# Masked softmax attention layer, then linear attention layer, both with conditioning

A Trainium2 kernel in raw Bass, and a series of changes to it. Each change is traced through the code, then its result is given.

The kernel sends 32 items through two attention layers, with hand-written instruction queues on each engine and semaphores as the only order between them. The first layer runs in `TURNS` turns of eight slots, and `stage` with `LAG_M` and `LAG_S` delays the row-maximum and score steps, so that several items are in flight. The second layer runs in rounds through `second`, of which the first two are interleaved with the last turns. Matrix products, many of them with operands split into high and low `F32R` parts, accumulate in the PSUM tensors `psT`, `psM`, `psY` and `psX`, and are read out by the scalar and vector engines, while GpSimd normalises and splits in SBUF. Setup work such as biases and conditioning borrows the same PSUM banks in the first turns, ordered by `p_pe`, `p_act`, `p_vb`, `p_ve` and `p_film`.

## The inputs

The reference program's inputs, by name, type and shape:

~~~text
x: float32 [32, 256, 256]
cond_2048: float32 [32, 512]
mask_BxS_ff1: float32 [32, 256]
mask_BxS_ik0: int32 [32, 256]
L0_cond_norm_w: float32 [256]
L0_cond_norm_b: float32 [256]
L0_cond_q_w: float32 [256, 256]
L0_cond_q_b: float32 [256]
L0_cond_k_w: float32 [256, 256]
L0_cond_k_b: float32 [256]
L0_cond_v_w: float32 [256, 256]
L0_cond_v_b: float32 [256]
L0_cond_emb_w: float32 [512, 512]
L0_cond_emb_b: float32 [512]
L0_cond_sb_norm_w: float32 [256]
L0_cond_sb_norm_b: float32 [256]
L0_cond_out_w: float32 [256, 256]
L0_cond_out_b: float32 [256]
L1_cond_norm_scale: float32 [256]
L1_cond_norm_bias: float32 [256]
L1_cond_Wq: float32 [256, 256]
L1_cond_bq: float32 [256]
L1_cond_Wk: float32 [256, 256]
L1_cond_bk: float32 [256]
L1_cond_Wv: float32 [256, 256]
L1_cond_bv: float32 [256]
L1_cond_film_emb_W: float32 [512, 512]
L1_cond_film_emb_b: float32 [512]
L1_cond_film_norm_scale: float32 [256]
L1_cond_film_norm_bias: float32 [256]
L1_cond_film_out_W: float32 [256, 256]
L1_cond_film_out_b: float32 [256]
~~~

## The kernel

This version passes the check below. Parts that the changes do not touch are left out, as marked.

~~~python
from contextlib import ExitStack
import numpy as np
import concourse.bass as bass
from concourse import mybir
F32 = mybir.dt.float32
F32R = mybir.dt.float32r
I32 = mybir.dt.int32
ALU = mybir.AluOpType
ACT = mybir.ActivationFunctionType
AX = mybir.AxisListType
B = 32
T = 256
D = 256
H = 16
DH = 16
E = 512
EPS = 1e-5
NEG = -1.0e30
RING = 4
LAG_M = 13
LAG_S = 26
LOADS = (4, 2, 2, 5)
SHIFTS, MASKS = slice(3, 128, 32), slice(7, 128, 32)
TURNS = B + 5
ROUNDS = B + 6
EARLY = {(B + 1, 6): 0, (B + 2, 4): 1}
def ok(n):
    return 0 <= n < B
def landed(n, ring, copies=1):
    return 16 * copies * (n // ring + 1)
def stage(t, i, lag):
    s = 8 * t + i - lag
    return s // 8, s % 8
def kernel_body(nc, x, cond, mask_f, mask_i, weights, emb, cols, rows, ident_d, diag_d, fill, out):
    md = nc.dram_tensor("mask_parts", (B, 2, T), F32, kind="Internal").ap()
    nd = nc.dram_tensor("key_mask", (B, T), F32, kind="Internal").ap()
    yd = nc.dram_tensor("y_normed", (B, 128, 2, D), F32, kind="Internal").ap()
    with ExitStack() as ctx:
        def sb(name, shape, dt=F32, scope=ctx):
            return scope.enter_context(nc.sbuf_tensor("sb_" + name, shape, dt))
        def sem(name):
            return ctx.enter_context(nc.semaphore(name))
        psT = [ctx.enter_context(nc.psum_tensor(f"psT{i}", [128, 1024], F32)) for i in range(2)]
        psMM = ctx.enter_context(nc.psum_tensor("psM", [128, 1024], F32))
        psM = [psMM[:, 512 * i:512 * i + 512] for i in range(2)]
        psY = ctx.enter_context(nc.psum_tensor("psY", [128, 512], F32))
        psX = ctx.enter_context(nc.psum_tensor("psX", [128, 512], F32))
# ... lines 48 to 85 left out
        FA = sb("FA", [128, 2, 2, B])
        FB = sb("FB", [128, 2, 2, B])
# ... lines 88 to 90 left out
        BD = sb("BD", [128, 4, 136])
# ... lines 92 to 97 left out
        with ExitStack() as first:
            EW = sb("EW", [128, 2, 4, 2 * D], scope=first)
        with ExitStack() as first:
            P = [sb(f"P{i}", [128, 1024], scope=first) for i in range(4)]
# ... lines 102 to 115 left out
        W = [[w[:, n, :, :] for n in range(3)] + [Wo[l][:, :, :]] for l, w in enumerate((W0, W1))]
        units = [u[:, :, :] for u in own + later + last]
        def unit():
            return units.pop(0)
# ... lines 120 to 132 left out
        R = [psT[0][:, 0:512], psT[0][:, 512:1024], psT[1][:, 0:512], psT[1][:, 512:1024],
# ... lines 134 to 172 left out
        def freed(eng, t):
            if 1 <= t <= 4:
                eng.wait_ge(s_sT, 8 * (B - 4 + t))
            if t == 4:
                eng.wait_ge(s_pv, 4 * B)
        @block.sync
        def _(sp):
            def xload(n):
                sp.dma_start(xt[n % 2][:, :, :], x[n].rearrange("(k p) d -> p k d", p=128)).then_inc(s_x[n % 2], 16)
            def filled(i):
                for w, tile in enumerate((Qs[i], Ks[i])):
                    sp.dma_start(tile[3:128:4, :, :], ones[:, w:w + 1, :].to_broadcast([32, 8, T])).then_inc(p_fill, 16)
# ... lines 185 to 226 left out
            def c_in(n):
                sp.wait_ge(s_cs, n + 1)
                sp.dma_start(Qs[n % RING][SHIFTS, :, :], ct[:, :]).then_inc(s_cin[n % 2], 16)
            def ystore(n):
                sp.wait_ge(s_y, n + 1)
                sp.dma_start(yd[n], Yn[n % 2][:, :, :]).then_inc(s_yo[n % 2], 16)
            def load(n):
                if n >= 3:
                    sp.wait_ge(e_xb, n - 2)
                sp.dma_start(xr[n % 3], x[n].rearrange("(k p) d -> p k d", p=128)).then_inc(e_xr[n % 3], 16)
            def yload(n):
                sp.wait_ge(s_yo[n % 2], landed(n, 2))
                if n >= 3:
                    sp.wait_ge(e_f0, n - 2)
                sp.dma_start(y0[n % 3], yd[n]).then_inc(e_y0[n % 3], 16)
# ... lines 242 to 255 left out
            for t in range(TURNS):
                if ok(t + 2):
                    sp.wait_ge(s_xn, t + 1)
                    xload(t + 2)
                if ok(t - 5):
# ... lines 261 to 286 left out
        def _(g):
# ... lines 288 to 291 left out
            def xnorm(n):
                g.wait_ge(s_st, 4 * n + 4)
                if n >= 1:
                    g.wait_ge(s_xn, n)
                k = slice(0, 2)
                g.tensor_scalar(ve[:, k], mv[:, k, 1], EPS, None, ALU.add).then_inc(s_rs, 1)
                g.wait_ge(s_rs, 3 * n + 1)
                g.tensor_tensor(rs[:, k], ve[:, k], ph[:, :], ALU.pow).then_inc(s_rs, 1)
                g.tensor_scalar(nm[:, k], mv[:, k, 0], -1.0, 0.0, ALU.mult, ALU.add).then_inc(s_rs, 1)
                g.wait_ge(s_rs, 3 * n + 3)
                if n >= 1:
                    g.wait_ge(s_xtr, n)
                for k in range(2):
                    ins = g.tensor_scalar(xn[:, k, :], xt[n % 2][:, k, :], nm[:, k:k + 1], rs[:, k:k + 1],
                                          ALU.add, ALU.mult)
                ins.then_inc(s_xn, 1)
            def ynorm(n):
                g.wait_ge(s_yd, 8 * n + 8)
                if n >= 1:
                    g.wait_ge(s_y, n)
                k = slice(2, 4)
                g.tensor_scalar(ve[:, k], mv[:, k, 1], EPS, None, ALU.add).then_inc(s_yr, 1)
                g.wait_ge(s_yr, 3 * n + 1)
                g.tensor_tensor(rs[:, k], ve[:, k], ph[:, :], ALU.pow).then_inc(s_yr, 1)
                g.tensor_scalar(nm[:, k], mv[:, k, 0], -1.0, 0.0, ALU.mult, ALU.add).then_inc(s_yr, 1)
                g.wait_ge(s_yr, 3 * n + 3)
                if n >= 2:
# ... lines 319 to 323 left out
            def split(n, w):
                g.wait_ge(s_qf, 2 * n + w + 1)
                g.tensor_scalar(qp[w][:, 0, :, :].bitcast(F32R), qp[w][:, 1, :, :], 1.0, 0.0, ALU.mult, ALU.add)\
                    .then_inc(s_hi, 1)
                g.wait_ge(s_hi, 2 * n + w + 1)
                g.tensor_tensor(qp[w][:, 1, :, :].bitcast(F32R), qp[w][:, 1, :, :], qp[w][:, 0, :, :], ALU.subtract)\
                    .then_inc(s_lo, 1)
            def csplit(n):
# ... lines 332 to 335 left out
                hi, lo = (cx[:, :, z, :].rearrange("p o (j k) -> p o j k", j=8) for z in range(2))
                g.tensor_scalar(hi.bitcast(F32R), c, 1.0, 0.0, ALU.mult, ALU.add).then_inc(s_cx, 1)
                g.wait_ge(s_cx, 2 * n + 1)
                g.tensor_tensor(lo.bitcast(F32R), c, hi, ALU.subtract).then_inc(s_cx, 1)
            g.wait_ge(p_pool, 3)
            xnorm(0)
# ... lines 342 to 345 left out
            def xb_(n):
                if n == 0:
                    g.wait_ge(s_ld[3], 16 * LOADS[3])
                g.wait_ge(e_xr[n % 3], landed(n, 3))
                if n >= 2:
                    g.wait_ge(e_x1, n - 1)
                g.tensor_tensor(xb[n % 2], xr[n % 3], ob0, ALU.add).then_inc(e_xb, 1)
            def rs_(n, l, used):
                k = slice(2 * l, 2 * l + 2)
                g.wait_ge(e_st[l], 4 * n + 4)
                if n >= 1:
                    g.wait_ge(used, n)
                g.tensor_scalar(ve[:, k], mv[:, k, 1], EPS, None, ALU.add).then_inc(e_rs[l], 1)
                g.wait_ge(e_rs[l], 4 * n + 1)
                g.tensor_tensor(rs[:, k], ve[:, k], ph[:, :], ALU.pow).then_inc(e_rs[l], 1)
                g.wait_ge(e_rs[l], 4 * n + 2)
                g.tensor_tensor(ve[:, k], mv[:, k, 0], rs[:, k], ALU.mult).then_inc(e_rs[l], 1)
                g.wait_ge(e_rs[l], 4 * n + 3)
                g.tensor_scalar(nm[:, k], ve[:, k], -1.0, None, ALU.mult).then_inc(e_rs[l], 1)
            def xo_(n):
                g.wait_ge(e_xn, n + 1)
                g.tensor_tensor(x1[n % 7], x1[n % 7], ob1, ALU.add).then_inc(e_xo, 1)
            def kb_(n):
                g.wait_ge(e_mk, n + 1)
                if n >= 1:
                    g.wait_ge(e_ke, n)
                g.tensor_tensor(kb[:, 0, :], kx[:, :], bq[:, 4:6], ALU.add).then_inc(e_kb, 1)
                g.wait_ge(e_kb, 2 * n + 1)
                g.tensor_tensor(kb[:, 1, :], bq[:, 4:6], kb[:, 0, :], ALU.subtract).then_inc(e_kb, 1)
            def ken_(n):
                g.wait_ge(e_kd, n + 1)
                if n >= 1:
                    g.wait_ge(e_kt, n)
                for i in range(2):
                    ins = g.tensor_scalar(ken[:, i, :], ke[:, i, :], kd2[:, i:i + 1], 1.0, ALU.mult, ALU.mult)
                ins.then_inc(e_ken, 1)
            def hl_(n):
                g.wait_ge(e_hh1, n + 1)
                if n >= 2:
                    g.wait_ge(e_o1, n - 1)
                g.tensor_tensor(hl[1][n % 2].bitcast(F32R), hb[1][n % 2], hh[1][n % 2], ALU.subtract).then_inc(e_hl1, 1)
            def qs_(n):
                g.wait_ge(e_mq, n + 1)
                q4 = tq[n % 2].rearrange("p k (h d) -> p (k h) d", d=DH)
                g.tensor_tensor(q4, q4, qm[:, :].rearrange("p (h a) -> p h a", a=1).to_broadcast([128, 2 * H, DH]),
                                ALU.add).then_inc(e_qs, 1)
# ... lines 392 to 427 left out
        def _(a):
            a.wait_ge(s_ld[0], 16 * LOADS[0])
            a.activation(ones[:, :, :].bitcast(F32R), fr[:, :, :], ACT.Identity)
            a.wait_ge(p_pe, 1)
            for k, dst in enumerate((mT, kT)):
                ins = a.activation(dst[:, :, :], psX[:, 2 * B * k:2 * B * k + 2 * B].rearrange("p (k b) -> p k b", k=2),
                                   ACT.Identity)
            ins.then_inc(p_act, 1)
            a.wait_ge(p_act, 1)
            def exps(t, i):
                n, g = stage(t, i, LAG_S)
                if ok(n):
                    G = 8 * n + g
                    a.wait_ge(s_sT, G + 1)
                    if G >= 4:
                        a.wait_ge(s_pv, (G - 4) // 2 + 1)
                    a.activation(P[G % 4][:, :], psT[G % 2][:, :], ACT.Exp).then_inc(s_ex, 1)
            def xturned(n):
                a.wait_ge(s_xtr, n + 1)
                if n >= 1:
                    a.wait_ge(s_vm, n)
                a.activation(xT[:, :, :].bitcast(F32R), psX[:, :].rearrange("p (k t) -> p k t", k=2),
                             ACT.Identity).then_inc(s_xT, 1)
            def qk(n, w):
                a.wait_ge(s_qm, 2 * n + w + 1)
                if n >= 1:
                    a.wait_ge(s_in[w][(n - 1) % RING], landed(n - 1, RING, (4, 5)[w]))
                for o in range(2):
                    ins = a.activation(qp[w][:, 1, o, :], psX[:, T * o:T * o + T], ACT.Identity,
                                       bias=bq[:, 2 * w + o:2 * w + o + 1])
                ins.then_inc(s_qf, 1)
            def vmask(n):
                a.wait_ge(s_vm, n + 1)
# ... lines 461 to 467 left out
            def cturned(n):
                a.wait_ge(s_ct, n + 1)
                if n >= 1:
                    a.wait_ge(s_cin[(n - 1) % 2], landed(n - 1, 2))
                a.activation(ct[:, :].bitcast(F32R), psY[0:64, 0:128], ACT.Identity).then_inc(s_cs, 1)
            def yturn(n, gr):
                a.wait_ge(s_pv, 4 * n + gr + 1)
                if n >= 2:
                    a.wait_ge(s_yt, 2 * n - 2)
                a.activation(yT[n % 2][:, gr, :], psY[:, 0:T], ACT.Identity).then_inc(s_ye, 1)
            def u_(n, l, src):
                a.wait_ge(e_f[l], n + 1)
# ... lines 480 to 487 left out
            def t_(n, l):
                a.wait_ge(e_u[l], n + 1)
                if n >= 2:
                    a.wait_ge(e_h[l], n - 1)
                a.activation(th[l][n % 2], ub[l][n % 2], ACT.Tanh).then_inc(e_t[l], 1)
            def xn_(n):
# ... lines 494 to 496 left out
                else:
                    a.wait_ge(s_xtr, B)
                for i in range(2):
                    ins = a.activation(xn[:, i, :], x1[n % 7][:, i, :], ACT.Identity, bias=nm[:, i:i + 1],
# ... lines 501 to 510 left out
            def xT_(n):
                a.wait_ge(e_tr, n + 1)
                if n >= 2:
                    a.wait_ge(e_q, n - 1)
                    a.wait_ge(e_k, n - 1)
                    a.wait_ge(e_v, n - 1)
                a.activation(xT1[n % 2].bitcast(F32R), r_tr, ACT.Identity).then_inc(e_xT, 1)
            def ke_(n):
                a.wait_ge(e_kb, 2 * n + 2)
# ... lines 520 to 525 left out
            def vk_(n):
                a.wait_ge(e_v, n + 1)
                if n >= 2:
                    a.wait_ge(e_kv, n - 1)
                for i in range(2):
                    ins = a.activation(vk[n % 2][:, i, :], r_v[:, i, :], ACT.Identity, scale=kT[:, i, n:n + 1])
                ins.then_inc(e_vk, 1)
            def hh_(n, l):
                a.wait_ge(e_h[l], n + 1)
                if n >= 2:
                    a.wait_ge(e_o[l], n - 1)
                a.activation(hh[l][n % 2].bitcast(F32R), hb[l][n % 2], ACT.Identity).then_inc(e_hh[l], 1)
            def qe_(n):
                a.wait_ge(e_qt, n + 1)
                if n >= 2:
                    a.wait_ge(e_y, n - 1)
                a.activation(qe[n % 2], r_qt, ACT.Exp).then_inc(e_qe, 1)
            def kn_(n):
                a.wait_ge(e_kt, n + 1)
                if n >= 2:
                    a.wait_ge(e_kv, n - 1)
                a.activation(kn[n % 2], r_kt, ACT.Identity).then_inc(e_kn, 1)
            def second(t):
                freed(a, t)
# ... lines 550 to 562 left out
                    hh_(t, 0)
                if ok(t - 2):
                    vk_(t - 2)
                if ok(t - 1):
                    xn_(t - 1)
                if ok(t - 2):
                    ke_(t - 2)
                if ok(t - 1):
                    xT_(t - 1)
                if ok(t - 5):
                    hh_(t - 5, 1)
                if ok(t - 4):
                    u_(t - 4, 1, r_f1)
            def slot(t, i):
                if (t, i) in ((0, 2), (0, 4)):
                    a.wait_ge(p_pe, 1 + i // 2)
                    a.wait_ge(s_ld[1], 16 * LOADS[1])
                    for c in range(i - 2, i):
                        ins = a.activation(bq[:, c:c + 1], psM[i // 2 - 1][:, c % 2:c % 2 + 1], ACT.Identity,
                                           bias=col[:, 0, 4 + c:5 + c])
                    ins.then_inc(p_act, 1)
                    a.wait_ge(p_act, 1 + i // 2)
                if (t, i) == (1, 2):
                    a.wait_ge(p_pe, 5)
                    a.activation(tc[:, :, :], psM[1][:, 0:4 * B].rearrange("p (k b) -> p k b", k=4), ACT.Tanh,
                                 scale=0.5).then_inc(p_act, 1)
                if (t, i) == (2, 2):
                    a.wait_ge(p_pe, 6)
                    for o in range(2):
                        a.activation(bq[:, 4 + o:5 + o], psT[0][:, 512 + o:513 + o], ACT.Identity,
                                     bias=col[:, 1, 6 + o:7 + o])
                        ins = a.activation(bq[:, 6 + o:7 + o], psT[0][:, 514 + o:515 + o], ACT.Identity,
                                           bias=col[:, 1, 16 + o:17 + o])
                    ins.then_inc(p_act, 1)
                if (t, i) == (2, 6):
                    a.wait_ge(p_pe, 7)
                    a.activation(ev[:, :, :, :], psT[0][:, 0:8 * B].rearrange("p (l o b) -> p l o b", l=2, o=4),
                                 ACT.Identity).then_inc(p_act, 1)
                if i == 0 and ok(t - 4):
                    yturn(t - 4, 1)
                if i == 1 and ok(t):
                    xturned(t)
                if i == 2 and ok(t - 4):
                    yturn(t - 4, 2)
                if i == 3 and ok(t):
                    qk(t, 0)
                if i == 4 and ok(t - 4):
                    yturn(t - 4, 3)
                if i == 5 and ok(t):
                    qk(t, 1)
                if i == 6 and ok(t - 3):
                    yturn(t - 3, 0)
                if i == 7 and ok(t - 2):
                    cturned(t - 2)
                if i == 7 and ok(t):
                    vmask(t)
                exps(t, i)
# ... lines 620 to 627 left out
        def _(v):
            def stats(n, k):
                if k == 0:
                    v.wait_ge(s_x[n % 2], landed(n, 2))
                    if n >= 1:
                        v.wait_ge(s_xn, n)
                v.bn_stats(st[:, k, :], xt[n % 2][:, k, :]).then_inc(s_st, 1)
                v.wait_ge(s_st, 4 * n + 2 * k + 1)
                v.bn_aggr(mv[:, k, :], st[:, k, :]).then_inc(s_st, 1)
            stats(0, 0)
            stats(0, 1)
            v.wait_ge(s_ld[0], 16 * LOADS[0])
            v.tensor_scalar(mr3[:, :], irow[:, :], 1, None, ALU.is_equal).then_inc(p_mneg, 1)
            v.wait_ge(p_mneg, 1)
            v.tensor_scalar(keep[:, :], mr3[:, :], -1.0, 1.0, ALU.mult, ALU.add).then_inc(p_mneg, 1)
            v.wait_ge(p_mneg, 2)
            v.tensor_scalar(mr3[:, :], mr3[:, :], NEG, None, ALU.mult).then_inc(p_mneg, 1)
            v.tensor_scalar(mr2[:, :], mrow[:, :], -1.0, 1.0, ALU.mult, ALU.add).then_inc(p_ve, 1)
            v.wait_ge(p_ve, 1)
            v.tensor_scalar(mr2[:, :], mr2[:, :], -1000000.0, None, ALU.mult).then_inc(p_ve, 1)
            v.wait_ge(p_ve, 2)
            v.tensor_copy(mp[:, 0, :].bitcast(F32R), mr2[:, :]).then_inc(p_ve, 1)
            v.wait_ge(p_ve, 3)
            v.tensor_tensor(mp[:, 1, :].bitcast(F32R), mr2[:, :], mp[:, 0, :], ALU.subtract).then_inc(p_ve, 1)
            def scaled(l, n, part):
                wh, wl, scaled_of = ((W0h, W0l, s_w0), (W1h, W1l, s_w1))[l]
# ... lines 654 to 663 left out
            def first_weight(n):
                v.wait_ge(s_lw[n], 16)
                scaled(0, n, 0)
                scaled(0, n, 1)
            def out_weight(l, part):
                if part == 0:
                    v.tensor_copy(Woh[l][:, :, :].bitcast(F32R), Wo[l][:, :, :]).then_inc(s_wo, 1)
                else:
                    v.wait_ge(s_wo, 2 * l + 1)
                    v.tensor_tensor(Wol[l][:, :, :].bitcast(F32R), Wo[l][:, :, :], Woh[l][:, :, :], ALU.subtract)\
                        .then_inc(s_wo, 1)
            v.wait_ge(s_ld[1], 16 * LOADS[1])
            first_weight(0)
            def film(step):
                if step == 0:
                    v.wait_ge(p_act, 6)
                    for l in range(2):
                        for d in range(2):
# ... lines 682 to 684 left out
                elif step < 3:
                    l = step - 1
                    for d in range(2):
                        v.tensor_scalar(FA[:, l, d, :], sc[:, l, d, :], col[:, l, 12 + d:13 + d], 0.5, ALU.mult,
                                        ALU.mult).then_inc(p_film, 1)
                        v.scalar_tensor_tensor(FB[:, l, d, :], sc[:, l, d, :], col[:, l, 14 + d:15 + d],
                                               ev[:, l, 2 + d, :], ALU.mult, ALU.add).then_inc(p_film, 1)
                else:
                    v.wait_ge(p_film, 14)
                    for l in range(2):
                        for d in range(2):
                            v.tensor_scalar(FB[:, l, d, :], FB[:, l, d, :], col[:, l, 10 + d:11 + d], 0.5, ALU.add,
                                            ALU.mult).then_inc(p_film, 1)
                    v.wait_ge(s_ld[3], 16 * LOADS[3])
                    for k in range(4):
                        v.tensor_copy(BD[:, k, 128:136], diag[:, 0:128].rearrange("p (h e) -> p h e", e=DH)[:, :, 0])\
                            .then_inc(p_film, 1)
            def reduce(n, j):
                v.wait_ge(s_sm, 8 * n + j + 1)
                if n >= 2 and j == 0:
                    v.wait_ge(s_cx, 2 * n - 2)
                v.tensor_reduce(cm[n % 2][:, 4 * j:4 * j + 4], psMM[:, :].rearrange("p (k t) -> p k t", k=4),
                                AX.X, ALU.max, negate=True).then_inc(s_mx, 1)
            def xlow(n):
                v.wait_ge(s_xT, n + 1)
                if n >= 1:
                    v.wait_ge(s_vm, n)
                v.tensor_tensor(xT2[:, :, :].bitcast(F32R), psX[:, :].rearrange("p (k t) -> p k t", k=2),
                                xT[:, :, :], ALU.subtract).then_inc(s_xl, 1)
            def divide(n, k):
                v.wait_ge(s_yt, 2 * n + k + 1)
# ... lines 716 to 720 left out
                v.tensor_tensor(yr[:, k, :].rearrange("p (h d) -> p h d", d=DH), ps[:, :, 0:16],
                                rd[:, :].rearrange("p (h a) -> p h a", a=1).to_broadcast([128, H, DH]),
                                ALU.mult).then_inc(s_yd, 1)
            def ystats(n, k):
                v.wait_ge(s_yd, 8 * n + 4 * k + 2)
                v.bn_stats(st[:, 2 + k, :], yr[:, k, :]).then_inc(s_yd, 1)
                v.wait_ge(s_yd, 8 * n + 4 * k + 3)
                v.bn_aggr(mv[:, 2 + k, :], st[:, 2 + k, :]).then_inc(s_yd, 1)
            def h_(n, l):
                v.wait_ge(e_t[l], n + 1)
                if n >= 2:
                    v.wait_ge(e_o[l], n - 1)
                v.scalar_tensor_tensor(hb[l][n % 2], th[l][n % 2], 1.0, ub[l][n % 2], ALU.add, ALU.mult)\
                    .then_inc(e_h[l], 1)
            def x1_(n):
                v.wait_ge(e_o0, n + 1)
                v.wait_ge(e_xb, n + 1)
                if n >= 7:
                    v.wait_ge(e_ob, n - 6)
                v.tensor_tensor(x1[n % 7], r_o0, xb[n % 2], ALU.add).then_inc(e_x1, 1)
            def st0_(n):
# ... lines 742 to 746 left out
                for i in range(2):
                    v.wait_ge(e_st0, 4 * n + 1 + i)
                    v.bn_aggr(mv[:, i, :], st[:, i, :]).then_inc(e_st0, 1)
            def st1_(n):
                v.wait_ge(e_yd, 2 * n + 2)
# ... lines 752 to 755 left out
                for i in range(2):
                    v.wait_ge(e_st1, 4 * n + 1 + i)
                    v.bn_aggr(mv[:, 2 + i, :], st[:, 2 + i, :]).then_inc(e_st1, 1)
            def xl_(n):
                v.wait_ge(e_xT, n + 1)
                if n >= 2:
                    v.wait_ge(e_q, n - 1)
                    v.wait_ge(e_k, n - 1)
                    v.wait_ge(e_v, n - 1)
                v.tensor_tensor(xTl[n % 2][:, :, :].bitcast(F32R), r_tr, xT1[n % 2], ALU.subtract).then_inc(e_xl, 1)
            def dk_(n):
                v.wait_ge(e_k, n + 1)
# ... lines 768 to 774 left out
            def kd_(n):
                v.wait_ge(e_ke, n + 1)
                if n >= 1:
                    v.wait_ge(e_ken, n)
                v.reciprocal(kd2[:, :], ksum[:, :]).then_inc(e_kd, 1)
# ... lines 780 to 787 left out
            def yd_(n):
                v.wait_ge(e_y, n + 1)
                if n >= 1:
                    v.wait_ge(e_yn, n)
                else:
                    v.wait_ge(s_y, B)
                ps = psT[0][:, :].rearrange("p (c w) -> p c w", c=4)
                v.reciprocal(rd2[:, :, :], ps[:, :, 128:136]).then_inc(e_yd, 1)
                v.wait_ge(e_yd, 2 * n + 1)
                v.tensor_tensor(yr[:, :, :].rearrange("p i (f h e) -> p (i f) h e", f=2, e=DH),
                                ps[:, :, 0:128].rearrange("p c (h e) -> p c h e", e=DH),
                                rd2[:, :, :].rearrange("p c (h a) -> p c h a", a=1).to_broadcast([128, 4, 8, DH]),
                                ALU.mult).then_inc(e_yd, 1)
            def hl_(n):
                v.wait_ge(e_hh0, n + 1)
                if n >= 2:
                    v.wait_ge(e_o0, n - 1)
                v.tensor_tensor(hl[0][n % 2].bitcast(F32R), hb[0][n % 2], hh[0][n % 2], ALU.subtract).then_inc(e_hl0, 1)
            def ob_(n):
                v.wait_ge(e_o1, n + 1)
                v.wait_ge(e_xo, n + 1)
                if n >= 1:
                    v.wait_ge(e_out, 16 * n)
                v.tensor_tensor(ob, r_o1, x1[n % 7], ALU.add).then_inc(e_ob, 1)
            def dq_(n):
                v.wait_ge(e_q, n + 1)
                if n >= 2:
                    v.wait_ge(e_qt, n - 1)
                v.tensor_tensor(tq[n % 2], r_q, qb1, ALU.add).then_inc(e_dq, 1)
            def mq_(n):
                v.wait_ge(e_dq, n + 1)
                if n >= 1:
                    v.wait_ge(e_qs, n)
                v.tensor_reduce(qm[:, :], tq[n % 2].rearrange("p k (h d) -> p (k h) d", d=DH), AX.X, ALU.max,
                                negate=True).then_inc(e_mq, 1)
# ... lines 823 to 832 left out
                    h_(t, 0)
                if ok(t - 2):
                    dk_(t - 2)
                    dq_(t - 2)
                    mq_(t - 2)
                if ok(t - 3):
                    bd_(t - 3)
                if ok(t):
                    hl_(t)
                if ok(t - 2):
                    kd_(t - 2)
                if ok(t - 6):
                    ob_(t - 6)
                if ok(t - 1):
                    xl_(t - 1)
                if ok(t - 3):
                    yd_(t - 3)
            def slot(t, i):
                if (t, i) == (0, 6):
                    v.wait_ge(p_pe, 4)
                    v.tensor_tensor(rb[:, 0, :], rb[:, 0, :], psY[:, 0:256], ALU.add).then_inc(p_vb, 1)
                    v.wait_ge(p_vb, 1)
                    v.tensor_copy(vbx[:, :].bitcast(F32R), rb[:, 0, :]).then_inc(p_vb, 1)
                    v.wait_ge(p_vb, 2)
                    v.tensor_tensor(vbx[64:128, :].bitcast(F32R), rb[64:128, 0, :], vbx[64:128, :], ALU.subtract)\
                        .then_inc(p_vb, 1)
                if (t, i) == (1, 2):
                    v.wait_ge(p_act, 4)
                    v.scalar_tensor_tensor(cT[:, :, :], tc[:, :, :], 1.0,
                                           psM[1][:, 0:4 * B].rearrange("p (k b) -> p k b", k=4),
                                           ALU.add, ALU.mult).then_inc(p_film, 1)
                    v.wait_ge(p_film, 1)
                    v.tensor_scalar(cT[:, :, :], cT[:, :, :], 0.5, None, ALU.mult).then_inc(p_film, 1)
                if (t, i) == (2, 2):
                    v.wait_ge(p_pe, 6)
                    v.tensor_tensor(rb[:, 2, :], rb[:, 2, :], psT[1][:, 0:256], ALU.add)
                    v.tensor_tensor(rb[:, 3, :], rb[:, 3, :], psT[1][:, 512:768], ALU.add).then_inc(p_ve, 1)
                if t == 5 and i % 2 == 1:
                    film(i // 2)
                if t in (6, 7, 8) and i in (1, 5):
                    scaled(1, t - 6, i // 4)
                if t in (9, 10) and i in (1, 5):
                    out_weight(t - 9, i // 4)
                n, j = stage(t, i, LAG_M)
                if ok(n):
                    reduce(n, j)
                if i == 0 and ok(t - 5):
                    divide(t - 5, 1)
                if i == 1 and ok(t):
                    xlow(t)
                if (t, i) == (0, 1):
                    stats(1, 0)
                    stats(1, 1)
                    first_weight(1)
                    first_weight(2)
                if i == 2 and ok(t - 5):
                    ystats(t - 5, 1)
                if i in (3, 5) and t >= 1 and ok(t + 1):
                    stats(t + 1, i // 2 - 1)
                if i == 4 and ok(t - 4):
                    divide(t - 4, 0)
                if i == 6 and ok(t - 4):
                    ystats(t - 4, 0)
            for t in range(TURNS):
                for i in range(8):
                    if (t, i) in EARLY:
                        second(EARLY[t, i])
                    slot(t, i)
            for t in range(len(EARLY), ROUNDS):
                second(t)
        @block.tensor
        def _(pe):
            def product(dst, lhs, rhs, o=None, r=None, last=True):
                def part(a, d, k):
                    return (a[:, d, :] if k is None else a[:, d, 128 * k:128 * k + 128]).bitcast(F32R)
                terms = [(a, b, d) for a, b in ((0, 1), (1, 0), (0, 0)) for d in range(2)]
                for m, (a, b, d) in enumerate(terms):
                    ins = pe.matmul(dst, part(lhs[a], d, o), part(rhs[b], d, r), start=(m == 0), stop=(last and m == 5))
                return ins
            def natural(dst, l, n):
                for i in range(2):
                    ins = product(dst[:, i, :], (hh[l][n % 2], hl[l][n % 2]), (Woh[l], Wol[l]), o=i)
                return ins
            def turned(dst, src):
                for a in range(2):
                    for b in range(2):
                        ins = pe.transpose(dst[:, a, 128 * b:128 * b + 128], src[b][:, 128 * a:128 * a + 128],
                                           ident[:, :])
                return ins
            def column(dst, l, w):
                for o in range(2):
                    for k in range(2):
                        ins = pe.matmul(dst[:, o:o + 1], W[l][w][:, k, 128 * o:128 * o + 128],
                                        col[:, l, 2 + k:3 + k], start=(k == 0), stop=(k == 1))
                return ins
            def row(dst, l, w):
                for k in range(2):
                    ins = pe.matmul(dst, col[:, l, 2 + k:3 + k].to_broadcast([128, 128]), W[l][w][:, k, :],
                                    start=(k == 0), stop=(k == 1))
                return ins
            def embed(c):
                for k in range(4):
                    ins = pe.matmul(psT[0][:, B * c:B * c + B], EW[:, c // 4, k, 128 * (c % 4):128 * (c % 4) + 128],
                                    cT[:, k, :], start=(k == 0), stop=(k == 3))
                return ins
            pe.wait_ge(s_ld[0], 16 * LOADS[0])
            pe.wait_ge(p_mneg, 2)
            for n, src in enumerate((mrow, keep)):
                for k in range(2):
                    c = 2 * B * n + B * k
                    ins = pe.transpose(psX[:, c:c + B], src[:, 128 * k:128 * k + 128], ident[0:B, 0:B])
            ins.then_inc(p_pe, 1)
            pe.wait_ge(p_act, 1)
            def scores(n, g):
                G = 8 * n + g
# ... lines 948 to 990 left out
            def cturn(n):
                pe.wait_ge(s_cx, 2 * n + 2)
                if n >= 1:
                    pe.wait_ge(s_ye, 4 * n - 3)
                pe.transpose(psY[0:64, 0:128], cx[:, :, :, :].rearrange("p o c k -> p (o c k)"), ident[:, :])\
                    .then_inc(s_ct, 1)
            def yturn(n, k):
                if k == 0:
                    pe.wait_ge(s_ye, 4 * n + 4)
                elif ok(n + 1):
                    pe.wait_ge(s_ye, 4 * n + 6)
                else:
                    pe.wait_ge(s_yd, 8 * n + 2)
                for q in range(4):
                    ins = pe.transpose(psY[:, 128 * q:128 * q + 128], yT[n % 2][:, q, 128 * k:128 * k + 128],
                                       ident[:, :])
                ins.then_inc(s_yt, 1)
            def xturn(n):
                pe.wait_ge(s_xn, n + 1)
                if n >= 1:
                    pe.wait_ge(s_v, n)
                for d in range(2):
                    for k in range(2):
                        ins = pe.transpose(psX[:, 256 * d + 128 * k:256 * d + 128 * k + 128],
                                           xn[:, k, 128 * d:128 * d + 128], ident[:, :])
                ins.then_inc(s_xtr, 1)
            def qk(n, w):
                if w == 0:
                    pe.wait_ge(s_xl, n + 1)
                else:
                    pe.wait_ge(s_qf, 2 * n + 1)
                for o in range(2):
                    ins = product(psX[:, 256 * o:256 * o + 256], (W0h[:, w, :, :], W0l[:, w, :, :]), (xT, xT2), o=o)
                ins.then_inc(s_qm, 1)
            def vals(n):
                pe.wait_ge(s_qf, 2 * n + 2)
                for k in range(2):
                    dst = psX[:, 256 * k:256 * k + 256]
                    product(dst, (xT, xT2), (W0h[:, 2, :, :], W0l[:, 2, :, :]), o=k, last=False)
                    ins = pe.matmul(dst, c64[:, :].bitcast(F32R), vbx[:, :].bitcast(F32R), start=False, stop=True)
                ins.then_inc(s_vm, 1)
# ... lines 1032 to 1119 left out
            def tr_(n):
# ... lines 1121 to 1123 left out
                if n >= 1:
                    pe.wait_ge(e_xl, n)
                turned(r_tr, [xn[:, i, :] for i in range(2)]).then_inc(e_tr, 1)
            def kt_(n):
                pe.wait_ge(e_ken, n + 1)
                if n >= 1:
                    pe.wait_ge(e_kn, n)
                turned(r_kt, [ken[:, i, :] for i in range(2)]).then_inc(e_kt, 1)
            def qt_(n):
                pe.wait_ge(e_qs, n + 1)
                pe.wait_ge(e_dq, n + 1)
                turned(r_qt, [tq[n % 2][:, i, :] for i in range(2)]).then_inc(e_qt, 1)
# ... lines 1136 to 1146 left out
                    q_(t - 2)
                if ok(t - 3):
                    kv_(t - 3)
                if ok(t - 6):
                    o1_(t - 6)
                if ok(t - 1):
                    tr_(t - 1)
                if ok(t - 3):
                    y_(t - 3)
                if ok(t - 4):
                    f1_(t - 4)
                if ok(t - 2):
                    qt_(t - 2)
            def slot(t, i):
                if (t, i) == (0, 1):
                    pe.wait_ge(s_ld[1], 16 * LOADS[1])
                if t == 0 and i in (1, 3):
                    pe.wait_ge(s_lw[i // 2], 16)
                    column(psM[i // 2][:, 0:2], 0, i // 2).then_inc(p_pe, 1)
                if (t, i) == (0, 5):
                    pe.wait_ge(s_lw[2], 16)
                    row(psY[:, 0:256], 0, 2).then_inc(p_pe, 1)
                if t == 0 and i in (2, 4, 6):
                    pe.wait_ge(s_w0, i)
                if (t, i) == (0, 6):
                    pe.wait_ge(p_vb, 3)
                    pe.wait_ge(p_pool, 2)
                if (t, i) == (1, 1):
                    pe.wait_ge(s_ld[2], 16 * LOADS[2])
                    pe.wait_ge(p_act, 3)
                    for k in range(4):
                        ins = pe.transpose(psM[1][:, B * k:B * k + B], cond_sb[:, 128 * k:128 * k + 128],
                                           ident[0:B, 0:B])
                    ins.then_inc(p_pe, 1)
                if (t, i) == (1, 5):
                    pe.wait_ge(p_act, 4)
                    pe.wait_ge(p_film, 2)
                if (t, i) == (3, 2):
                    pe.wait_ge(p_act, 6)
                    pe.wait_ge(p_ve, 5)
                    pe.wait_ge(p_pool, 4)
                n, g = stage(t, i, LAG_S)
                if ok(n):
                    scores(n, g)
                n, j = stage(t, i, LAG_M)
                if ok(n):
                    rowmax(n, j)
                if 13 <= 8 * t + i < 21:
                    ins = embed(8 * t + i - 13)
                    if (t, i) == (2, 4):
                        ins.then_inc(p_pe, 1)
                if (t, i) == (2, 1):
                    pe.wait_ge(s_ld[3], 16 * LOADS[3])
                    column(psT[0][:, 512:514], 1, 1)
                    column(psT[0][:, 514:516], 1, 2)
                    row(psT[1][:, 0:256], 1, 0)
                    row(psT[1][:, 512:768], 1, 2).then_inc(p_pe, 1)
                if i == 0 and ok(t):
                    xturn(t)
                if i == 0 and ok(t - 5):
                    yturn(t - 5, 1)
                if i == 1 and ok(t - 4):
                    values(t - 4, 2)
                if i == 2 and ok(t):
                    qk(t, 0)
                if i == 3 and ok(t - 4):
                    values(t - 4, 3)
                if i == 4 and ok(t - 4):
                    yturn(t - 4, 0)
                if i == 4 and ok(t):
                    qk(t, 1)
                if i == 5 and ok(t - 3):
                    values(t - 3, 0)
# ... lines 1220 to 1227 left out
                    if (t, i) in EARLY:
                        second(EARLY[t, i])
                    slot(t, i)
            for t in range(len(EARLY), ROUNDS):
                second(t)
def layer(inputs, l, names):
    return [inputs[f"L{l}_cond_{n}"] for n in names.split()]
def by_d(arrays):
    return [np.moveaxis(np.asarray(a).reshape(*a.shape[:-1], 4, 2, 2, DH), (-3, -2, -1, -4), (-4, -3, -2, -1))
            .reshape(a.shape) for a in arrays]
def packed(inputs):
    w = [by_d(layer(inputs, 0, "q_w k_w")) + layer(inputs, 0, "v_w out_w"), layer(inputs, 1, "Wq Wk Wv film_out_W")]
    w = np.stack([np.stack([np.asarray(a).reshape(2, 128, D) for a in ws]) for ws in w])
    e = np.stack([np.asarray(layer(inputs, 0, "emb_w")[0]), np.asarray(layer(inputs, 1, "film_emb_W")[0])])
    c = [layer(inputs, 0, "norm_w norm_b") + by_d(layer(inputs, 0, "q_b k_b"))
         + layer(inputs, 0, "emb_b sb_norm_w sb_norm_b v_b"),
         layer(inputs, 1, "norm_scale norm_bias bq bk film_emb_b film_norm_scale film_norm_bias bv")]
    c = np.stack([np.concatenate([np.asarray(a).reshape(-1, 128) for a in cs]) for cs in c])
    fill = np.zeros((2, 16, 2, T), np.float32)
    fill[:, 1::8, 0] = fill[:, 0::8, 1] = 1.0
    r = np.stack([np.asarray(a) for a in layer(inputs, 0, "v_b out_b") + layer(inputs, 1, "bq bv film_out_b")])
    return {
        "weights": np.ascontiguousarray(w.transpose(3, 0, 1, 2, 4)),
        "emb": np.ascontiguousarray(e.reshape(2, 4, 128, 2 * D).transpose(2, 0, 1, 3)),
        "cols": np.ascontiguousarray(c.transpose(2, 0, 1)),
        "rows": r,
        "ident": np.eye(128, dtype=np.float32),
        "diag": np.kron(np.eye(128 // DH, dtype=np.float32), np.ones((DH, DH), np.float32)),
        "fill": fill.reshape(32, 2, T),
    }
def kernel(**inputs):
    import concourse.bacc as bacc
    from concourse.bass_utils import run_bass_kernel_spmd
    nc = bacc.Bacc("TRN2", target_bir_lowering=False, num_devices=1)
    given = {
        "x": inputs["x"], "cond": inputs["cond_2048"], "mask_f": inputs["mask_BxS_ff1"],
        "mask_i": inputs["mask_BxS_ik0"],
    }
    arrays, args = {}, []
    for name, a in (given | packed(inputs)).items():
        a = np.ascontiguousarray(a)
        arrays[f"in_{name}"] = a
        args.append(nc.dram_tensor(f"in_{name}", a.shape, mybir.dt.from_np(a.dtype), kind="ExternalInput").ap())
    args.append(nc.dram_tensor("out_0", (B, T, D), F32, kind="ExternalOutput").ap())
    kernel_body(nc, *args)
    r = run_bass_kernel_spmd(nc, [arrays], core_ids=[0])
    return r.results[0]["out_0"]
~~~

## The check

Each version is built for the chip and then run in the instruction-level simulator with its race detector on. The run must end, and the outputs must be finite and agree with the reference within bounds. A version can fail by a data race (a PSUM bank conflict among them), a semaphore race, a deadlock, NaN or inf, wrong values, a read of memory that it has not written, or a refusal by the build. The simulator fills memory that was never written with NaN and refuses most reads of bytes that still belong to an earlier tile.

## Change 1, to the kernel above

~~~diff
--- before.py
+++ after.py
@@ -1173,7 +1173,6 @@
                     pe.wait_ge(p_pool, 2)
                 if (t, i) == (1, 1):
                     pe.wait_ge(s_ld[2], 16 * LOADS[2])
-                    pe.wait_ge(p_act, 3)
                     for k in range(4):
                         ins = pe.transpose(psM[1][:, B * k:B * k + B], cond_sb[:, 128 * k:128 * k + 128],
                                            ident[0:B, 0:B])
~~~

The change removes the tensor queue's wait for `p_act` to reach 3 before it transposes `cond_sb` into `psM[1]`. Two things are to be checked: whether another wait the tensor queue has passed by then, such as `s_qf` in `vals(0)`, follows the scalar engine's bias reads of `psM[1]`, and whether the scalar queue's own wait on `p_act` completes those reads before it raises that semaphore.

`psM[1]` holds the second `column` result. The tensor queue writes it in slot (0, 3) and raises `p_pe` to 3, and the scalar queue reads it in slot (0, 4) into columns 2 and 3 of `bq`. The transposes of `cond_sb` write that bank in slot (1, 1). Before them, at (0, 6), the tensor queue waits for `s_w0` 6 and `p_vb` 3, which guard operands of `vals(0)`, and `vals(0)`, which must come before `xturn(1)` reuses `psX` at (1, 0), opens with `pe.wait_ge(s_qf, 2 * n + 2)`, a count of 2. `qk(0, 0)` gives the first count in scalar slot (0, 3). `qk(0, 1)` gives the second in slot (0, 5), behind the reads.

`p_act` is 1 after `mT` and `kT`, 2 after slot (0, 2), and 3 from the last read of slot (0, 4). The scalar queue then stops at `a.wait_ge(p_act, 1 + i // 2)`, which is 3 there. The Trainium skill's page "PSUM — Partial Sum Buffer" states that this queue is strict FIFO and that an increment attached to an engine instruction fires on its completion. `s_qf` 2 therefore implies `p_act` 3, and both reads of `psM[1]` are over before the transposes begin.

Verdict: it passes the check.

Result: the version passed the check.

## Change 2, to the kernel above

~~~diff
--- before.py
+++ after.py
@@ -848,7 +848,7 @@
                 if ok(t - 3):
                     yd_(t - 3)
             def slot(t, i):
-                if (t, i) == (0, 6):
+                if (t, i) == (0, 2):
                     v.wait_ge(p_pe, 4)
                     v.tensor_tensor(rb[:, 0, :], rb[:, 0, :], psY[:, 0:256], ALU.add).then_inc(p_vb, 1)
                     v.wait_ge(p_vb, 1)
@@ -856,15 +856,15 @@
                     v.wait_ge(p_vb, 2)
                     v.tensor_tensor(vbx[64:128, :].bitcast(F32R), rb[64:128, 0, :], vbx[64:128, :], ALU.subtract)\
                         .then_inc(p_vb, 1)
-                if (t, i) == (1, 2):
+                if (t, i) == (1, 4):
                     v.wait_ge(p_act, 4)
                     v.scalar_tensor_tensor(cT[:, :, :], tc[:, :, :], 1.0,
                                            psM[1][:, 0:4 * B].rearrange("p (k b) -> p k b", k=4),
                                            ALU.add, ALU.mult).then_inc(p_film, 1)
                     v.wait_ge(p_film, 1)
                     v.tensor_scalar(cT[:, :, :], cT[:, :, :], 0.5, None, ALU.mult).then_inc(p_film, 1)
-                if (t, i) == (2, 2):
-                    v.wait_ge(p_pe, 6)
+                if (t, i) == (2, 7):
+                    v.wait_ge(p_pe, 7)
                     v.tensor_tensor(rb[:, 2, :], rb[:, 2, :], psT[1][:, 0:256], ALU.add)
                     v.tensor_tensor(rb[:, 3, :], rb[:, 3, :], psT[1][:, 512:768], ALU.add).then_inc(p_ve, 1)
                 if t == 5 and i % 2 == 1:
~~~

The change moves three vector-engine setup steps to other slots, `vbx` earlier and `cT` and `rb` later, the last now waiting for `p_pe` 7. Two things are to be checked: whether the tensor queue can raise `p_pe` to 4 with only the vector work issued before slot (0, 2), and whether the `rb` reads of `psT[1]` finish before `scores` overwrites it, with no circular wait through `p_ve`.

In the vector queue's `slot`, nothing else is selected from (0, 2) to (0, 5): `stage` with `LAG_M` 13 gives a negative item, `stats` asks for `t >= 1`, and `divide` and `ystats` ask for `t` of at least 4. The `vbx` step keeps its place in the queue, behind slot (0, 1) with `xlow(0)`, `first_weight(1)` and `first_weight(2)`. The tensor queue raises `p_pe` to 4 at (0, 5) and asks for `p_vb` 3 only at (0, 6).

The `rb` step raises `p_ve` from 4 to 5. The tensor queue waits for 5 at (3, 2), the slot where `LAG_S` 26 places the first `scores`, after that wait. `p_pe` 7 comes from `embed(7)` at (2, 4). The vector work ahead of (2, 7) ends with `reduce(1, 1)`, whose `rowmax` stands in tensor slot (2, 6). Both precede (3, 2), so no circle closes.

`cT` now follows `stats(2, 0)`, which needs `s_xn` 2, a count that `xturn(1)` asks for at (1, 0). The tensor queue waits for `p_film` 2 at (1, 5), ahead of the first `rowmax` and `embed`.

Verdict: it passes the check.

Result: the version passed the check.

## Change 3, on top of change 2

~~~diff
--- before.py
+++ after.py
@@ -586,18 +586,18 @@
                     a.wait_ge(p_pe, 5)
                     a.activation(tc[:, :, :], psM[1][:, 0:4 * B].rearrange("p (k b) -> p k b", k=4), ACT.Tanh,
                                  scale=0.5).then_inc(p_act, 1)
-                if (t, i) == (2, 2):
+                if (t, i) == (2, 5):
                     a.wait_ge(p_pe, 6)
+                    a.activation(ev[:, :, :, :], psT[0][:, 0:8 * B].rearrange("p (l o b) -> p l o b", l=2, o=4),
+                                 ACT.Identity).then_inc(p_act, 1)
+                if (t, i) == (2, 7):
+                    a.wait_ge(p_pe, 7)
                     for o in range(2):
                         a.activation(bq[:, 4 + o:5 + o], psT[0][:, 512 + o:513 + o], ACT.Identity,
                                      bias=col[:, 1, 6 + o:7 + o])
                         ins = a.activation(bq[:, 6 + o:7 + o], psT[0][:, 514 + o:515 + o], ACT.Identity,
                                            bias=col[:, 1, 16 + o:17 + o])
                     ins.then_inc(p_act, 1)
-                if (t, i) == (2, 6):
-                    a.wait_ge(p_pe, 7)
-                    a.activation(ev[:, :, :, :], psT[0][:, 0:8 * B].rearrange("p (l o b) -> p l o b", l=2, o=4),
-                                 ACT.Identity).then_inc(p_act, 1)
                 if i == 0 and ok(t - 4):
                     yturn(t - 4, 1)
                 if i == 1 and ok(t):
@@ -884,6 +884,12 @@
                     stats(1, 0)
                     stats(1, 1)
                     first_weight(1)
+                    v.wait_ge(s_rs, 5)
+                    v.wait_ge(s_xtr, 1)
+                    for k in range(2):
+                        ins = v.tensor_scalar(xn[:, k, :], xt[1][:, k, :], mv[:, k, 0:1], rs[:, k:k + 1],
+                                              ALU.subtract, ALU.mult)
+                    ins.then_inc(s_xn, 1)
                     first_weight(2)
                 if i == 2 and ok(t - 5):
                     ystats(t - 5, 1)
@@ -1007,7 +1013,9 @@
                 ins.then_inc(s_yt, 1)
             def xturn(n):
                 pe.wait_ge(s_xn, n + 1)
-                if n >= 1:
+                if n == 2:
+                    pe.wait_ge(s_qf, 4)
+                elif n >= 3:
                     pe.wait_ge(s_v, n)
                 for d in range(2):
                     for k in range(2):
~~~

The change reorders the scalar reads of `ev` and `bq`, adds a vector-engine write of `xn` for item 1, and changes the wait in `xturn(2)`. Two things are to be checked: whether `xn` is written and `s_xn` raised once per item across `xnorm` and the new code, and whether the waits `p_pe` 6 before `ev` and `s_qf` 4 in `xturn(2)` cover every conflicting access to `psT[0]` and `psX`.

The diff leaves `xnorm` alone, and `xnorm(1)` gave the `s_xn` 2 that `xturn(1)` needs in the version it starts from. It waits for `s_st` 8, `s_xn` 1, `s_rs` 4 and 6 and `s_xtr` 1, then writes both halves of `xn` on GpSimd. The new vector loop in slot (0, 1) waits for `s_rs` 5 and `s_xtr` 1 and writes the same `xn[:, k, :]`. `s_xn` 1 belongs to item 0, so neither engine waits for the other's write, and two writes to `xn` are unordered. `s_xn` also gains two counts for item 1, so `xturn(2)` finds its 3 before item 2 is written.

`p_pe` 6 is raised at (2, 1), behind `embed(4)`. `ev` reads columns 0 to 255 of `psT[0]`, and `embed(6)` and `embed(7)` write 192 to 255 at (2, 3) and (2, 4), before `p_pe` 7. That is a second fault. `s_qf` 4 in `xturn(2)` only repeats the wait that `vals(1)` passes before writing `psX`, so it orders nothing after that write, and `xturn(1)` is left with no `s_v` wait at all. These faults lie in turns 1 and 2; the two `xn` writes wait for nothing past slot (0, 2), and the race between them is met first.

Verdict: it fails with a data race.

Result: the version failed with a data race.

~~~text
RaceCondition: Single-core race (core 0)
WRITE(sb_xn) without proper synchronization with prior op WRITE(sb_xn) which is DVE instruction #25, but this WRITE is only synchronized with DVE instructions through #20.
Prior Instruction I-6483 : DVE TensorScalarPtr wait:S[s_xtr]>=1 out=[dt.float32@sb_xn_set:[[512, 128], [1, 256]]] in=[dt.float32@sb_xt1_set:[[512, 128], [1, 256]], dt.float32@sb_mv_set:[[8, 128], [1, 1]], dt.float32@sb_rs_set:[[4, 128], [1, 1]]] op0=AluOpType.subtract reverse0=False op1=AluOpType.mult reverse1=False apply_transpose=False is_tensor_scalar_addr=False is_scalar_tensor_tensor=False is_tensor_tensor_scan=False negate_second_output=False 
[cut]
~~~

## Change 4, on top of change 1

~~~diff
--- before.py
+++ after.py
@@ -578,7 +578,7 @@
                     a.wait_ge(p_pe, 1 + i // 2)
                     a.wait_ge(s_ld[1], 16 * LOADS[1])
                     for c in range(i - 2, i):
-                        ins = a.activation(bq[:, c:c + 1], psM[i // 2 - 1][:, c % 2:c % 2 + 1], ACT.Identity,
+                        ins = a.activation(bq[:, c:c + 1], psM[0][:, c:c + 1], ACT.Identity,
                                            bias=col[:, 0, 4 + c:5 + c])
                     ins.then_inc(p_act, 1)
                     a.wait_ge(p_act, 1 + i // 2)
@@ -589,9 +589,9 @@
                 if (t, i) == (2, 2):
                     a.wait_ge(p_pe, 6)
                     for o in range(2):
-                        a.activation(bq[:, 4 + o:5 + o], psT[0][:, 512 + o:513 + o], ACT.Identity,
+                        a.activation(bq[:, 4 + o:5 + o], psT[1][:, 256 + o:257 + o], ACT.Identity,
                                      bias=col[:, 1, 6 + o:7 + o])
-                        ins = a.activation(bq[:, 6 + o:7 + o], psT[0][:, 514 + o:515 + o], ACT.Identity,
+                        ins = a.activation(bq[:, 6 + o:7 + o], psT[1][:, 258 + o:259 + o], ACT.Identity,
                                            bias=col[:, 1, 16 + o:17 + o])
                     ins.then_inc(p_act, 1)
                 if (t, i) == (2, 6):
@@ -1162,7 +1162,7 @@
                     pe.wait_ge(s_ld[1], 16 * LOADS[1])
                 if t == 0 and i in (1, 3):
                     pe.wait_ge(s_lw[i // 2], 16)
-                    column(psM[i // 2][:, 0:2], 0, i // 2).then_inc(p_pe, 1)
+                    column(psM[0][:, i - 1:i + 1], 0, i // 2).then_inc(p_pe, 1)
                 if (t, i) == (0, 5):
                     pe.wait_ge(s_lw[2], 16)
                     row(psY[:, 0:256], 0, 2).then_inc(p_pe, 1)
@@ -1196,8 +1196,8 @@
                         ins.then_inc(p_pe, 1)
                 if (t, i) == (2, 1):
                     pe.wait_ge(s_ld[3], 16 * LOADS[3])
-                    column(psT[0][:, 512:514], 1, 1)
-                    column(psT[0][:, 514:516], 1, 2)
+                    column(psT[1][:, 256:258], 1, 1)
+                    column(psT[1][:, 258:260], 1, 2)
                     row(psT[1][:, 0:256], 1, 0)
                     row(psT[1][:, 512:768], 1, 2).then_inc(p_pe, 1)
                 if i == 0 and ok(t):
~~~

The change puts both layer-0 `column` results side by side in `psM[0]`, and the layer-1 ones in `psT[1]` beside the first `row` result. Two things are to be checked: whether the second `column` write to `psM[0]` is kept apart from the scalar engine's read of the first in that bank, and whether the scalar and vector reads of `psT[1]`'s first bank are kept apart.

`psM[0]` is columns 0 to 511 of `psMM` in FP32, one 2 KiB bank. Tensor slot (0, 1) writes columns 0 and 1 and raises `p_pe` to 2; scalar slot (0, 2) waits for that and reads them. Tensor slot (0, 3) now writes columns 2 and 3 of the same bank, and its own wait is `pe.wait_ge(s_lw[i // 2], 16)`, a weight load. In between, the tensor queue waits for `s_w0` 2 and, in `qk(0, 0)`, for `s_xl` 1. `xlow(0)` raises `s_xl` after `s_xT` 1, which `xturned(0)` gives in scalar slot (0, 1), ahead of the bias reads. No wait follows those reads, so the second `column` can write the bank while the scalar engine reads it. The Trainium skill's page "PSUM — Partial Sum Buffer" counts this as a collision even at disjoint columns, with wrong data in the read.

Columns 0 to 511 of `psT[1]` are likewise one bank. In slot (2, 2) the vector engine reads 0 to 255 and the scalar engine 256 to 259, both after `p_pe` 6 alone. Two readers collide too, but that fault lies in turn 2, after the one in turn 0.

Verdict: it fails with a data race.

Result: the version failed with a data race.

~~~text
PsumBankConflict: PSUM bank conflict (core 0): PE WRITE(psM) and the earlier Activation READ(psM) both use PSUM bank 4, partitions 0-31, and nothing orders them: the earlier instruction is Activation instruction #6 and engine PE is only synchronized with Activation instructions through #4. Two engines may not access one 2048-byte PSUM bank within the same 32-partition quadrant at the same time, reads included and whether or not their bytes overlap (here partitions 0-127 on Activation and 0-127 on PE): the bank is one single-ported RAM per partition and the hardware does not arbitrate. On trn2 the NEFF runs to completion and NRT reports TRAINIUM_NC_ERROR_TYPE_PSUM_COLLISION (NRT_EXEC_COMPLETED_WITH_ERR, code 1004), a colliding read can return corrupted data and a colliding Activation or DVE write is mostly dropped; measured for every pairing of a PE write, an Activation read or write and a DVE read or write in one block, clean across quadrants and across banks. Order the two with a semaphore wait, or put them on different banks. (neuron-cc's scheduler fences such pairs, in a pass concourse does not run; Tile serializes the accesses to each PSUM bank.)
[cut]
~~~
